# A change to a kernel

A Trainium2 kernel in Tile for eight cores. Each change is traced through the code before it is run; then its result is given, and at the end why.

## The reference

~~~python
import numpy as np
import jax
import jax.numpy as jnp
def _softmax(x, axis=-1):
    return jax.nn.softmax(x, axis=axis)
def _gelu(x):
    return jax.nn.gelu(x, approximate=True)
def _silu(x):
    return jax.nn.silu(x)
def _sigmoid(x):
    return jax.nn.sigmoid(x)
def _layernorm(x, axis=-1, eps=1e-05):
    m = jnp.mean(x, axis=axis, keepdims=True)
    v = jnp.var(x, axis=axis, keepdims=True)
    return (x - m) / jnp.sqrt(v + eps)
def _scatter_add(tgt, idx, src, axis=0):
    return tgt.at[idx].add(src)
def _segment_sum(src, seg, n):
    return jax.ops.segment_sum(src, seg, n)
kernel_name = 'mk_adj_resnorm_d2_adj_r2_95c6bc'
def setup_float32(seed: int=0):
    np.random.seed(seed)
    _w = jnp.asarray
    def _rec_inputs():
        import jax
        import jax.numpy as jnp
        _gk = jax.random.key(0)
        x = -0.0002928 + 1 * jax.random.normal(jax.random.fold_in(_gk, 1), (2048, 512), jnp.float32)
        _a = jax.random.bernoulli(jax.random.fold_in(_gk, 2), 0.00390625, (2048, 2048))
        _a = jnp.logical_or(_a, jnp.swapaxes(_a, -1, -2))
        _a = jnp.logical_or(_a, jnp.eye(2048, dtype=bool))
        _af = _a.astype(jnp.float32)
        adj = _af
        return (x, adj)
    x, adj = _rec_inputs()
    def _L0_gnn_setup():
        import jax, jax.numpy as jnp
        import numpy as np
        N = 2048
        D_IN = 512
        H = 16
        DH = D_IN // H
        ALPHA = 0.2
        MASK_VAL = -65500.0
        key = jax.random.key(0)
        ks = jax.random.split(key, 7)
        x = jax.random.normal(ks[0], (N, D_IN), dtype=jnp.float32)
        adj = jax.random.randint(ks[1], (N, N), 0, 2).astype(jnp.float32)
        s = 1.0 / np.sqrt(D_IN)
        W_seq = jax.random.normal(ks[2], (D_IN, D_IN), dtype=jnp.float32) * s
        a1 = jax.random.normal(ks[3], (DH,), dtype=jnp.float32) / np.sqrt(DH)
        a2 = jax.random.normal(ks[4], (DH,), dtype=jnp.float32) / np.sqrt(DH)
        W_out = jax.random.normal(ks[5], (D_IN, D_IN), dtype=jnp.float32) * s
        b_out = jax.random.normal(ks[6], (D_IN,), dtype=jnp.float32) * 0.01
        return {'x': x, 'adj': adj, 'W_seq': W_seq, 'a1': a1, 'a2': a2, 'W_out': W_out, 'b_out': b_out}
    _L0_gnn_all = _L0_gnn_setup()
    _L0_gnn_in = {k: v for k, v in _L0_gnn_all.items() if k in ('W_seq', 'a1', 'a2', 'W_out', 'b_out')}
    del _L0_gnn_all
    def _L1_gnn_setup():
        import jax, jax.numpy as jnp
        import numpy as np
        N = 4096
        D = 512
        def adjacent_mat(adj):
            adj = adj + jnp.eye(adj.shape[0], dtype=adj.dtype)
            deg = jnp.sum(adj, axis=1)
            dinv = jnp.where(deg > 0, deg ** (-0.5), 0.0).astype(adj.dtype)
            return dinv[:, None] * adj * dinv[None, :]
        key = jax.random.key(0)
        k1, k2 = jax.random.split(key)
        x = jax.random.normal(k1, (N, D), dtype=jnp.float32)
        Coefficient2 = 1e-08 * jnp.ones((N, N), dtype=jnp.float32)
        A = jax.random.uniform(k2, (N, N), dtype=jnp.float32)
        return {'x': x, 'Coefficient2': Coefficient2, 'A': A}
    _L1_gnn_all = _L1_gnn_setup()
    _L1_gnn_in = {k: v for k, v in _L1_gnn_all.items() if k in ()}
    del _L1_gnn_all
    return {'x': x, 'adj': adj, 'L0_gnn_W_seq': _L0_gnn_in['W_seq'], 'L0_gnn_a1': _L0_gnn_in['a1'], 'L0_gnn_a2': _L0_gnn_in['a2'], 'L0_gnn_W_out': _L0_gnn_in['W_out'], 'L0_gnn_b_out': _L0_gnn_in['b_out']}
def reference_float32(x, adj, L0_gnn_W_seq, L0_gnn_a1, L0_gnn_a2, L0_gnn_W_out, L0_gnn_b_out):
    import jax
    import jax.numpy as jnp
    def _L0_gnn_ref(x, adj, W_seq, a1, a2, W_out, b_out):
        import jax, jax.numpy as jnp
        import numpy as np
        N = 2048
        D_IN = 512
        H = 16
        DH = D_IN // H
        ALPHA = 0.2
        MASK_VAL = -65500.0
        seq = (x @ W_seq).reshape(N, H, DH)
        score1 = jnp.einsum('nhd,d->hn', seq, a1)
        score2 = jnp.einsum('nhd,d->hn', seq, a2)
        scores = score1[:, :, None] + score2[:, None, :]
        scores = jax.nn.leaky_relu(scores, negative_slope=ALPHA)
        scores = scores + (1.0 - adj)[None, :, :] * MASK_VAL
        attn = jax.nn.softmax(scores, axis=-1)
        hidden = jnp.einsum('hij,jhd->ihd', attn, seq).reshape(N, D_IN)
        hidden = hidden @ W_out + b_out
        return jax.nn.elu(hidden)
    def _L1_gnn_ref(x, Coefficient2, A):
        import jax, jax.numpy as jnp
        import numpy as np
        N = 4096
        D = 512
        def adjacent_mat(adj):
            adj = adj + jnp.eye(adj.shape[0], dtype=adj.dtype)
            deg = jnp.sum(adj, axis=1)
            dinv = jnp.where(deg > 0, deg ** (-0.5), 0.0).astype(adj.dtype)
            return dinv[:, None] * adj * dinv[None, :]
        A_c = jax.lax.stop_gradient(A)
        adj = adjacent_mat((A_c + A_c.T) * 0.5)
        y = Coefficient2 @ adj
        y = y @ x
        return y
    x = _layernorm(x + _L0_gnn_ref(x, adj, L0_gnn_W_seq, L0_gnn_a1, L0_gnn_a2, L0_gnn_W_out, L0_gnn_b_out), axis=-1)
    x = _layernorm(x + _L1_gnn_ref(x, adj, adj), axis=-1)
    return x
_drawn_inputs = setup_float32
def setup_float32(seed=0):
    import zlib
    import numpy as np
    out = dict(_drawn_inputs(seed))
    spreads = {}
    factors = {}
    for name, (base, spread) in spreads.items():
        noise = np.random.default_rng([zlib.crc32(name.encode()), seed]).standard_normal(out[name].shape)
        drawn = base * np.exp(spread * noise) if base else spread * noise
        out[name] = jnp.asarray(drawn.astype(out[name].dtype))
    for name, factor in factors.items():
        out[name] = (out[name] * factor).astype(out[name].dtype)
    return out
def setup_inputs():
    return {k: jnp.asarray(v).astype(jnp.bfloat16) for k, v in setup_float32(0).items()}
def reference(**inputs):
    out = reference_float32(**{k: v.astype(jnp.float32) for k, v in inputs.items()})
    return jax.tree.map(lambda v: v.astype(jnp.bfloat16), out)
~~~

## The kernel

This version passes the check below.

~~~python
from concourse import mybir
import concourse.bass as bass
from concourse.masks import make_identity
A = mybir.AluOpType
AF = mybir.ActivationFunctionType
BF = mybir.dt.bfloat16
F32 = mybir.dt.float32
AX = mybir.AxisListType
N, D, H, DH = 2048, 512, 16, 32
NI = 256
CLAMP = 40.0
PATTERN = ("CBAA", "CBAB", "CBAA", "CBAB", "CBAA", "CBAB", "CBAC", "CBAA")
def input_shard_spec():
    return {"x": (("core_a", "core_b", "hbm"), None)}
def kernel(tc, ins, outs):
    nc = tc.nc
    x, adj, W, a1, a2, Wo, bo = (ins[k] for k in (
        "x", "adj", "L0_gnn_W_seq", "L0_gnn_a1", "L0_gnn_a2", "L0_gnn_W_out", "L0_gnn_b_out"))
    out = outs[0]
    with (
        tc.sbuf_pool(name="const", bufs=1) as cp,
        tc.sbuf_pool(name="big", bufs=1) as bp,
        tc.sbuf_pool(name="work", bufs=2) as wp,
        tc.sbuf_pool(name="relu", bufs=4) as rp,
        tc.sbuf_pool(name="R", bufs=5) as Rp,
        tc.psum_pool(name="pu", bufs=6) as pu,
        tc.psum_pool(name="pacc", bufs=1) as pacc,
    ):
        pm = pu
        xI = bp.tile([128, 2, 512], BF, name="xI")
        nc.sync.dma_start(out=xI[:], in_=x[:, :].rearrange("(t p) f -> p t f", p=128))
        ab = cp.tile([128, 2, DH], BF, name="ab")
        nc.scalar.dma_start(out=ab[:, 0, :], in_=a1[:].partition_broadcast(128))
        nc.scalar.dma_start(out=ab[:, 1, :], in_=a2[:].partition_broadcast(128))
        Wt = bp.tile([128, 4, 512], BF, name="Wt")
        nc.sync.dma_start(out=Wt[:], in_=W[:, :].rearrange("(t p) f -> p t f", p=128))
        pid = nc.sync.partition_id()
        arow = bp.tile([128, 2, N], BF, name="arow")
        for t in range(2):
            nc.sync.dma_start(out=arow[:, t, :], in_=adj[bass.ds(pid * NI + t * 128, 128), :])
        acl = bp.tile([128, 16, NI], BF, name="acl")
        nc.sync.dma_start(out=acl[:], in_=adj[:, bass.ds(pid * NI, NI)].rearrange("(t p) f -> p t f", p=128))
        ident = cp.tile([128, 128], BF, name="ident")
        make_identity(nc, ident[:])
        ones_bf = cp.tile([128, 128], BF, name="ones_bf")
        nc.vector.memset(ones_bf[:], 1.0)
        mhalf = cp.tile([128, 2], F32, name="mhalf")
        nc.vector.memset(mhalf[:], -0.5)
        Gpad = cp.tile([128, 2, 2, 128], BF, name="Gpad")
        nc.vector.memset(Gpad[:], 0.0)
        nc.vector.memset(Gpad[:].rearrange("p a t (r c) -> p (a t r) c", c=32)[:, :, 4:5], 1.0)
        ohs = cp.tile([128, 5], F32, name="ohs")
        nc.vector.tensor_reduce(out=ohs[:], in_=ident[:].rearrange("p (r c) -> p c r", r=4)[:, 0:5, :], axis=AX.X, op=A.add)
        neg4 = cp.tile([128, 1], F32, name="neg4")
        nc.vector.tensor_scalar(out=neg4[:], in0=ohs[:, 4:5], scalar1=-1.0, scalar2=None, op0=A.mult)
        xT = bp.tile([128, 4, NI], BF, name="xT")
        for kk in range(2):
            pt = pm.tile([128, 2, 256], BF, tag="m")
            for k in range(2):
                for t in range(2):
                    nc.tensor.transpose(pt[:, k, t * 128:(t + 1) * 128], xI[:, t, (2 * kk + k) * 128:(2 * kk + k + 1) * 128], ident[:])
            if kk:
                nc.scalar.copy(xT[:, 2:4, :], pt[:])
            else:
                nc.vector.tensor_copy(xT[:, 0:2, :], pt[:])
        Vown = bp.tile([128, 2, H, DH + 1], BF, name="Vown")
        sc = cp.tile([128, 2, 2, H], F32, name="sc")
        s2c = cp.tile([128, 2, H], F32, name="s2c")
        Fih = cp.tile([128, 2, H], F32, name="Fih")
        GTown = bp.tile([128, NI], BF, name="GTown")
        CT = bp.tile([128, NI], BF, name="CT")
        sq = []
        def scores(a, t):
            pr = wp.tile([128, H, DH], F32, tag="pr", name=f"pr{a}{t}")
            nc.vector.tensor_tensor(out=pr[:], in0=sq[t][:].rearrange("p (h d) -> p h d", h=H),
                                    in1=ab[:, a, :].unsqueeze(1).to_broadcast([128, H, DH]), op=A.mult)
            nc.vector.tensor_reduce(out=sc[:, a, t, :], in_=pr[:], axis=AX.X, op=A.add)
            nc.scalar.activation(Gpad[:, a, t, :].rearrange("p (r c) -> p r c", c=32)[:, :, 0:4],
                                 sc[:, a, t, :].rearrange("p (r q) -> p r q", r=4), AF.Exp, scale=0.8)
        def padT(a, dst):
            pt = pm.tile([128, 256], BF, tag="m", name=f"padT{a}")
            for t in range(2):
                nc.tensor.transpose(pt[:, t * 128:(t + 1) * 128], Gpad[:, a, t, :], ident[:])
            nc.scalar.copy(dst, pt[:])
        for t in range(2):
            ps = pm.tile([128, 512], F32, tag="m", name=f"seq{t}")
            for k in range(4):
                nc.tensor.matmul(ps[:], lhsT=xT[:, k, t * 128:(t + 1) * 128], rhs=Wt[:, k, :], start=(k == 0), stop=(k == 3))
            sq.append(ps)
            scores(1, t)
            nc.vector.tensor_scalar(out=s2c[:, t, :], in0=sc[:, 1, t, :], scalar1=CLAMP, scalar2=-CLAMP, op0=A.min, op1=A.max)
            nc.scalar.activation(Fih[:, t, :], s2c[:, t, :], AF.Exp, scale=0.2)
            nc.vector.tensor_tensor(out=Vown[:, t, :, 0:DH], in0=ps[:].rearrange("p (h d) -> p h d", h=H),
                                    in1=Fih[:, t, :].unsqueeze(2).to_broadcast([128, H, DH]), op=A.mult)
            nc.scalar.copy(Vown[:, t, :, DH], Fih[:, t, :])
        padT(1, GTown[:])
        GT = bp.tile([128, 8, NI], BF, name="GT")
        V = bp.tile([128, 2, 8, H * (DH + 1)], BF, name="V")
        Z = bp.tile([128, 2, 8, 512], BF, name="Z")
        Y = bp.tile([128, 2, 8, 512], BF, name="Y")
        O = bp.tile([128, 2, 8, 512], BF, name="O")
        cc_cm = tc.collective(replica_groups=[list(range(8))], shared_outs=[GT[:], V[:], Z[:], Y[:], O[:]], sems=9)
        with cc_cm as cc:
            sm = cc.sems
            cc.remote_dma_broadcast_einops(GT[:], GTown[:], remote_sem=sm[0], repeat="R p f -> S p R f")
            for t in range(2):
                cc.remote_dma_broadcast_einops(V[:, t], Vown[:, t].rearrange("p h d -> p (h d)"), remote_sem=sm[1 + t], repeat="R p f -> S p R f")
            for t in range(2):
                scores(0, t)
            padT(0, CT[:])
            rhsA = bp.tile([128, 4, NI], BF, name="rhsA")
            for q in range(4):
                rhs_done = nc.vector.tensor_scalar(out=rhsA[:, q, :], in0=CT[:], scalar1=ohs[:, q:q + 1], scalar2=neg4[:], op0=A.mult, op1=A.add)
            adjT = bp.tile([128, 16, NI], BF, name="adjT")
            SumT = bp.tile([128, 16, NI], BF, name="SumT")
            for j4 in range(4):
                pt = pm.tile([128, 4, 256], BF, tag="m", name=f"at{j4}")
                for jj in range(4):
                    for t in range(2):
                        nc.tensor.transpose(pt[:, jj, t * 128:(t + 1) * 128], arow[:, t, (4 * j4 + jj) * 128:(4 * j4 + jj + 1) * 128], ident[:])
                if j4 % 2:
                    nc.vector.tensor_copy(adjT[:, 4 * j4:4 * j4 + 4, :], pt[:])
                else:
                    nc.scalar.copy(adjT[:, 4 * j4:4 * j4 + 4, :], pt[:])
            for j4 in range(4):
                nc.vector.tensor_tensor(out=SumT[:, 4 * j4:4 * j4 + 4, :], in0=acl[:, 4 * j4:4 * j4 + 4, :], in1=adjT[:, 4 * j4:4 * j4 + 4, :], op=A.add)
            cc.wait_inc(sm[0], 16, acquire=[GT[:]])
            for t in range(2):
                cc.wait_inc(sm[1 + t], 16, acquire=[V[:, t]])
            Wot = bp.tile([128, 4, 512], BF, name="Wot")
            brow = cp.tile([1, 512], BF, name="brow")
            for d in (nc.sync.dma_start(out=Wot[:], in_=Wo[:, :].rearrange("(t p) f -> p t f", p=128)),
                      nc.sync.dma_start(out=brow[:], in_=bo[:].unsqueeze(0))):
                tc.add_manual_dep(d.ins, rhs_done.ins.name, mybir.DependencyInfo(mybir.DependencyClass.Sync, mybir.DependencyReason.DATA), reason="late load")
            x1 = bp.tile([128, 2, 512], F32, name="x1")
            zown = bp.tile([128, 2, 512], BF, name="zown")
            dz = bp.tile([128, 2, 512], F32, name="dz")
            yown = bp.tile([128, 2, 512], BF, name="yown")
            oown = bp.tile([128, 2, 512], BF, name="oown")
            def layernorm(dst, src):
                st = wp.tile([128, 6], F32, tag="st")
                nc.vector.bn_stats(out=st[:], in_=src)
                mv = wp.tile([128, 2], F32, tag="mv")
                nc.vector.bn_aggr(out=mv[:], in_=st[:])
                rs = wp.tile([128, 1], F32, tag="rs")
                nc.vector.tensor_scalar(out=rs[:], in0=mv[:, 1:2], scalar1=1e-5, scalar2=None, op0=A.add)
                nc.gpsimd.tensor_tensor(out=rs[:], in0=rs[:], in1=mhalf[:, 0:1], op=A.pow)
                nc.vector.tensor_scalar(out=dst, in0=src, scalar1=mv[:, 0:1], scalar2=rs[:], op0=A.subtract, op1=A.mult)
            steps = [(t, j) for t in range(2) for j in range(16)]
            accs, Rs, rls, banks = {}, {}, {}, {}
            hns = {}
            def rank(s):
                t, j = steps[s]
                tt, c = divmod(j, 8)
                banks[s] = [pu.tile([128, 512], F32, tag="m", name=f"u{s}_{r}") for r in range(4)]
                for r in range(4):
                    nc.tensor.matmul(banks[s][r][:].rearrange("p (q i) -> p q i", q=4),
                                     lhsT=GT[32 * r:32 * r + 32, c, tt * 128:(tt + 1) * 128],
                                     rhs=rhsA[32 * r:32 * r + 32, :, t * 128:(t + 1) * 128], start=True, stop=True)
            def mask_of(s):
                t, j = steps[s]
                tt, c = divmod(j, 8)
                return adjT[:, 2 * c + tt, t * 128:(t + 1) * 128]
            def mask4(s, n=4):
                return mask_of(s).unsqueeze(1).to_broadcast([128, n, 128])
            def slot(s, r):
                tiles = Rs[s]
                return tiles[r][:] if r < 2 else tiles[2][:, 4 * (r - 2):4 * (r - 2) + 4, :]
            def weights(s):
                kinds = PATTERN[s % len(PATTERN)]
                Rs[s] = [Rp.tile([128, 4, 128], BF, tag="R0", name=f"R{s}_0"), Rp.tile([128, 4, 128], BF, tag="R1", name=f"R{s}_1"),
                         Rp.tile([128, 8, 128], BF, tag="R2", name=f"R{s}_2")]
                r0 = rp.tile([128, 4, 128], BF, tag="r0", name=f"rl{s}_0")
                r2 = rp.tile([128, 8, 128], BF, tag="r2", name=f"rl{s}_2")
                rls[s] = [r0[:], None, r2[:, 0:4, :], r2[:, 4:8, :], r2]
                for r in range(4):
                    uv = banks[s][r][:].rearrange("p (q i) -> p q i", q=4)
                    if kinds[r] == "B":
                        nc.vector.scalar_tensor_tensor(out=slot(s, r), in0=uv, scalar=0.0, in1=mask4(s), op0=A.max, op1=A.mult)
                    else:
                        nc.scalar.activation(rls[s][r], uv, AF.Relu)
                        if kinds[r] == "C":
                            nc.gpsimd.tensor_tensor(out=slot(s, r), in0=rls[s][r], in1=mask4(s), op=A.mult)
            def masks(s):
                kinds = PATTERN[s % len(PATTERN)]
                if kinds[2:] == "AA":
                    nc.vector.tensor_tensor(out=Rs[s][2][:], in0=rls[s][4][:], in1=mask4(s, 8), op=A.mult)
                    return
                for r in range(4):
                    if kinds[r] == "A":
                        nc.vector.tensor_tensor(out=slot(s, r), in0=rls[s][r], in1=mask4(s), op=A.mult)
            def attend(s):
                t, j = steps[s]
                tt, c = divmod(j, 8)
                if j == 0:
                    accs[t] = pacc.tile([128, 2, 512], F32, tag="acc", name=f"acc{t}")
                acc = accs[t]
                for k in range(2):
                    nc.tensor.matmul(acc[:, k, 0:264], lhsT=mask_of(s), rhs=V[:, tt, c, k * 264:(k + 1) * 264],
                                     start=(j == 0), stop=False)
                for h in (4, 5, 6, 7, 8, 9, 10, 11, 12, 13, 14, 15, 0, 1, 2, 3):
                    k, hh = divmod(h, 8)
                    nc.tensor.matmul(acc[:, k, hh * 33:hh * 33 + 33], lhsT=slot(s, h // 4)[:, h % 4, :],
                                     rhs=V[:, tt, c, h * 33:h * 33 + 33],
                                     start=False, stop=(j == 15 and h in (15, 3)))
            dinv = cp.tile([128, 2], F32, name="dinv")
            hdinv = cp.tile([128, 2], F32, name="hdinv")
            deg = cp.tile([128, 2], F32, name="deg")
            gpos = cp.tile([128, 2], F32, name="gpos")
            def degrees():
                for t in range(2):
                    ps = pm.tile([128, 1], F32, tag="m")
                    for jt in range(16):
                        nc.tensor.matmul(ps[:], lhsT=SumT[:, jt, t * 128:(t + 1) * 128], rhs=ones_bf[:, 0:1], start=(jt == 0), stop=(jt == 15))
                    nc.vector.tensor_scalar(out=deg[:, t:t + 1], in0=ps[:], scalar1=0.5, scalar2=1.0, op0=A.mult, op1=A.add)
                nc.vector.tensor_scalar(out=gpos[:], in0=deg[:], scalar1=0.0, scalar2=None, op0=A.is_gt)
                nc.vector.tensor_scalar(out=deg[:], in0=deg[:], scalar1=1e-30, scalar2=None, op0=A.max)
                nc.gpsimd.tensor_tensor(out=dinv[:], in0=deg[:], in1=mhalf[:], op=A.pow)
            def degrees2():
                nc.vector.tensor_scalar(out=degs[:, :, 0], in0=gpos[:], scalar1=-1e30, scalar2=1e30, op0=A.mult, op1=A.add)
                nc.vector.tensor_tensor(out=degs[:, :, 0], in0=degs[:, :, 0], in1=deg[:], op=A.max)
                nc.vector.tensor_tensor(out=dinv[:], in0=dinv[:], in1=gpos[:], op=A.mult)
                nc.vector.tensor_scalar(out=hdinv[:], in0=dinv[:], scalar1=0.5, scalar2=None, op0=A.mult)
            hids, hTs, es, pss, accs_sb, mvs, rss = {}, {}, {}, {}, {}, {}, {}
            degs = cp.tile([128, 2, 2], F32, name="degs")
            nc.vector.memset(degs[:], 1.0)
            def evac(t):
                accs_sb[t] = a_sb = wp.tile([128, H, DH + 1], F32, tag="accsb", name=f"accsb{t}")
                for b in range(2):
                    nc.scalar.copy(a_sb[:, 8 * b:8 * b + 8, :], accs[t][:, b, 0:264].rearrange("p (h d) -> p h d", h=8))
            def norm(t):
                rec = wp.tile([128, H], F32, tag="rec")
                hids[t] = hid = wp.tile([128, H, DH], BF, tag="hid", name=f"hid{t}")
                if t in accs_sb:
                    nc.vector.reciprocal(rec[:], accs_sb[t][:, :, DH])
                    nc.vector.tensor_tensor(out=hid[:], in0=accs_sb[t][:, :, 0:DH], in1=rec[:].unsqueeze(2).to_broadcast([128, H, DH]), op=A.mult)
                    return
                for b in range(2):
                    av = accs[t][:, b, 0:264].rearrange("p (h d) -> p h d", h=8)
                    nc.vector.reciprocal(rec[:, 8 * b:8 * b + 8], av[:, :, DH])
                    nc.vector.tensor_tensor(out=hid[:, 8 * b:8 * b + 8, :], in0=av[:, :, 0:DH],
                                            in1=rec[:, 8 * b:8 * b + 8].unsqueeze(2).to_broadcast([128, 8, DH]), op=A.mult)
            def bias(t):
                pss[t] = ps = pm.tile([128, 512], F32, tag="m", name=f"wo{t}")
                nc.tensor.matmul(ps[:], lhsT=ones_bf[0:1, :], rhs=brow[:], start=True, stop=False)
            def hidT(t):
                hTs[t] = hT = wp.tile([128, 4, 128], BF, tag="hT", name=f"hT{t}")
                hv = hids[t][:].rearrange("p h d -> p (h d)")
                for b in range(2):
                    pt = pm.tile([128, 2, 128], BF, tag="m", name=f"ht{t}{b}")
                    for d in range(2):
                        nc.tensor.transpose(pt[:, d, :], hv[:, (2 * b + d) * 128:(2 * b + d + 1) * 128], ident[:])
                    nc.scalar.copy(hT[:, 2 * b:2 * b + 2, :], pt[:])
            def wout(t):
                ps = pss[t]
                for dt in range(4):
                    nc.tensor.matmul(ps[:], lhsT=hTs[t][:, dt, :], rhs=Wot[:, dt, :], start=False, stop=(dt == 3))
                es[t] = e = wp.tile([128, 512], F32, tag="e", name=f"e{t}")
                nc.scalar.activation(e[:], ps[:], AF.Exp)
            def resid(t):
                e, ps = es[t], pss[t]
                nc.vector.scalar_tensor_tensor(out=e[:], in0=e[:], scalar=1.0, in1=xI[:, t, :], op0=A.min, op1=A.add)
                nc.vector.scalar_tensor_tensor(out=e[:], in0=ps[:], scalar=0.0, in1=e[:], op0=A.max, op1=A.add)
                st = wp.tile([128, 6], F32, tag="st")
                nc.vector.bn_stats(out=st[:], in_=e[:])
                mvs[t] = mv = wp.tile([128, 2], F32, tag="mv", name=f"mv{t}")
                nc.vector.bn_aggr(out=mv[:], in_=st[:])
                rss[t] = rs = wp.tile([128, 2], F32, tag="rs2", name=f"rs2_{t}")
                nc.vector.tensor_scalar(out=rs[:], in0=degs[:, t, :], scalar1=mv[:, 1:2], scalar2=None, op0=A.mult)
                nc.vector.scalar_tensor_tensor(out=rs[:], in0=degs[:, t, :], scalar=1e-5, in1=rs[:], op0=A.mult, op1=A.add)
                nc.gpsimd.tensor_tensor(out=rs[:], in0=rs[:], in1=mhalf[:], op=A.pow)
            def send_z(t):
                e, mv, rs = es[t], mvs[t], rss[t]
                nc.vector.tensor_scalar(out=zown[:, t, :], in0=e[:], scalar1=mv[:, 0:1], scalar2=rs[:, 0:1], op0=A.subtract, op1=A.mult)
                cc.remote_dma_broadcast_einops(Z[:, t], zown[:, t, :], remote_sem=sm[3 + t], repeat="R p f -> S p R f")
            def keep_x1(t):
                e, mv, rs = es[t], mvs[t], rss[t]
                nc.vector.tensor_scalar(out=x1[:, t, :], in0=e[:], scalar1=mv[:, 0:1], scalar2=rs[:, 1:2], op0=A.subtract, op1=A.mult)
                nc.vector.tensor_scalar(out=dz[:, t, :], in0=zown[:, t, :], scalar1=dinv[:, t:t + 1], scalar2=None, op0=A.mult)
            ET = mybir.EngineType
            LAG = 3
            with tc.manual_schedule(engines={ET.PE, ET.DVE, ET.Activation, ET.Pool}):
                for s in range(32 + LAG):
                    if s < 32:
                        rank(s)
                    if s >= LAG:
                        attend(s - LAG)
                    if s < 32:
                        weights(s)
                    if 1 <= s < 33:
                        masks(s - 1)
                    if s == 6:
                        degrees()
                    if s == 9:
                        degrees2()
                    if s == 15 + LAG:
                        evac(0)
                    if s == 16 + LAG:
                        norm(0)
                    if s == 17 + LAG:
                        bias(0)
                        hidT(0)
                    if s == 18 + LAG:
                        wout(0)
                    if s == 19 + LAG:
                        resid(0)
                    if s == 21 + LAG:
                        send_z(0)
                    if s == 23 + LAG:
                        keep_x1(0)
                bias(1)
                norm(1)
                hidT(1)
                wout(1)
                resid(1)
                send_z(1)
                keep_x1(1)
                def propagate(pss, lhs, src, tt):
                    for t in range(2):
                        for r in range(8):
                            nc.tensor.matmul(pss[t][:], lhsT=lhs[:, 2 * r + tt, t * 128:(t + 1) * 128], rhs=src[:, tt, r, :],
                                             start=(tt == 0 and r == 0), stop=(tt == 1 and r == 7))
                ps = [pm.tile([128, 512], F32, tag="m", name=f"y1_{t}") for t in range(2)]
                for tt in range(2):
                    cc.wait_inc(sm[3 + tt], 16, acquire=[Z[:, tt]])
                    propagate(ps, SumT, Z, tt)
                for t in range(2):
                    nc.vector.scalar_tensor_tensor(out=yown[:, t, :], in0=ps[t][:], scalar=hdinv[:, t:t + 1], in1=dz[:, t, :], op0=A.mult, op1=A.add)
                    cc.remote_dma_broadcast_einops(Y[:, t], yown[:, t, :], remote_sem=sm[5 + t], repeat="R p f -> S p R f")
                ps = [pm.tile([128, 512], F32, tag="m", name=f"y2_{t}") for t in range(2)]
                for tt in range(2):
                    cc.wait_inc(sm[5 + tt], 16, acquire=[Y[:, tt]])
                    propagate(ps, adjT, Y, tt)
                for t in range(2):
                    e = wp.tile([128, 512], F32, tag="e", name=f"f{t}")
                    nc.vector.tensor_tensor(out=e[:], in0=ps[t][:], in1=x1[:, t, :], op=A.add)
                    layernorm(oown[:, t, :], e[:])
                    cc.remote_dma_broadcast_einops(O[:, t], oown[:, t, :], remote_sem=sm[7 + t], repeat="R p f -> S p R f")
            for t in range(2):
                cc.wait_inc(sm[7 + t], 16, acquire=[O[:, t]])
        ov = out[:, :].rearrange("(r t p) f -> t p r f", t=2, p=128)
        for t in range(2):
            nc.sync.dma_start(out=ov[t], in_=O[:, t])
~~~

## The check

Each version is built for the chip and then run in the instruction-level simulator with its race detector on. The run must end, and the outputs must be finite and agree with the reference within bounds. A version can fail by a data race, a semaphore race, a deadlock, NaN or inf, wrong values, a read of memory that it has not written, or a refusal by the build. The simulator fills memory that was never written with NaN and refuses most reads of bytes that still belong to an earlier tile. Tile gives a tile its slot at its first write; tiles of one tag take their slots in the order in which the code first writes them, while other ready work may be reordered; a deadlock over slots is found when the kernel is built. The race detector takes semaphore waits and drains, with what follows from them, as order. Queue order serves between TensorE's matmuls and transposes, except in the row-tile case below; on another engine it does not order a compute instruction's write after an earlier compute instruction's read, whatever the distance. It also counts as data races, when nothing orders them, two engines on one PSUM bank and 32-partition quadrant, reads included; two matmuls from different row tiles of one tiling mode into one bank and quadrant; and two Pool instructions in which different Q7 cores both read or both write the same 16 partitions, the cores being counted from each operand's start partition. A wait on an engine's compute instruction covers its earlier compute instructions. Most reads of SBUF or PSUM bytes last written under another tensor's name are refused, padding included.

## Change 1, to the kernel above

~~~diff
--- before.py
+++ after.py
@@ -9,6 +9,8 @@
 N, D, H, DH = 2048, 512, 16, 32
 NI = 256
 CLAMP = 40.0
+LIMIT = 40.0
+VW = H * (DH + 1)
 PATTERN = ("CBAA", "CBAB", "CBAA", "CBAB", "CBAA", "CBAB", "CBAC", "CBAA")
 def input_shard_spec():
     return {"x": (("core_a", "core_b", "hbm"), None)}
@@ -23,6 +25,7 @@
         tc.sbuf_pool(name="work", bufs=2) as wp,
         tc.sbuf_pool(name="relu", bufs=4) as rp,
         tc.sbuf_pool(name="R", bufs=5) as Rp,
+        tc.sbuf_pool(name="exact", bufs=1) as xp,
         tc.psum_pool(name="pu", bufs=6) as pu,
         tc.psum_pool(name="pacc", bufs=1) as pacc,
     ):
@@ -63,8 +66,10 @@
                 nc.scalar.copy(xT[:, 2:4, :], pt[:])
             else:
                 nc.vector.tensor_copy(xT[:, 0:2, :], pt[:])
-        Vown = bp.tile([128, 2, H, DH + 1], BF, name="Vown")
-        sc = cp.tile([128, 2, 2, H], F32, name="sc")
+        U16 = mybir.dt.uint16
+        Vown = bp.tile([128, 2, VW + 2 * H], U16, name="Vown")
+        s1 = cp.tile([128, 2, H], F32, name="s1")
+        sc = {0: [s1[:, t, :] for t in range(2)], 1: [Vown[:, t, VW:].bitcast(F32) for t in range(2)]}
         s2c = cp.tile([128, 2, H], F32, name="s2c")
         Fih = cp.tile([128, 2, H], F32, name="Fih")
         GTown = bp.tile([128, NI], BF, name="GTown")
@@ -74,9 +79,9 @@
             pr = wp.tile([128, H, DH], F32, tag="pr", name=f"pr{a}{t}")
             nc.vector.tensor_tensor(out=pr[:], in0=sq[t][:].rearrange("p (h d) -> p h d", h=H),
                                     in1=ab[:, a, :].unsqueeze(1).to_broadcast([128, H, DH]), op=A.mult)
-            nc.vector.tensor_reduce(out=sc[:, a, t, :], in_=pr[:], axis=AX.X, op=A.add)
+            nc.vector.tensor_reduce(out=sc[a][t], in_=pr[:], axis=AX.X, op=A.add)
             nc.scalar.activation(Gpad[:, a, t, :].rearrange("p (r c) -> p r c", c=32)[:, :, 0:4],
-                                 sc[:, a, t, :].rearrange("p (r q) -> p r q", r=4), AF.Exp, scale=0.8)
+                                 sc[a][t].rearrange("p (r q) -> p r q", r=4), AF.Exp, scale=0.8)
         def padT(a, dst):
             pt = pm.tile([128, 256], BF, tag="m", name=f"padT{a}")
             for t in range(2):
@@ -88,14 +93,15 @@
                 nc.tensor.matmul(ps[:], lhsT=xT[:, k, t * 128:(t + 1) * 128], rhs=Wt[:, k, :], start=(k == 0), stop=(k == 3))
             sq.append(ps)
             scores(1, t)
-            nc.vector.tensor_scalar(out=s2c[:, t, :], in0=sc[:, 1, t, :], scalar1=CLAMP, scalar2=-CLAMP, op0=A.min, op1=A.max)
+            nc.vector.tensor_scalar(out=s2c[:, t, :], in0=sc[1][t], scalar1=CLAMP, scalar2=-CLAMP, op0=A.min, op1=A.max)
             nc.scalar.activation(Fih[:, t, :], s2c[:, t, :], AF.Exp, scale=0.2)
-            nc.vector.tensor_tensor(out=Vown[:, t, :, 0:DH], in0=ps[:].rearrange("p (h d) -> p h d", h=H),
+            Vh = Vown[:, t, 0:VW].bitcast(BF).rearrange("p (h d) -> p h d", h=H)
+            nc.vector.tensor_tensor(out=Vh[:, :, 0:DH], in0=ps[:].rearrange("p (h d) -> p h d", h=H),
                                     in1=Fih[:, t, :].unsqueeze(2).to_broadcast([128, H, DH]), op=A.mult)
-            nc.scalar.copy(Vown[:, t, :, DH], Fih[:, t, :])
+            nc.scalar.copy(Vh[:, :, DH], Fih[:, t, :])
         padT(1, GTown[:])
         GT = bp.tile([128, 8, NI], BF, name="GT")
-        V = bp.tile([128, 2, 8, H * (DH + 1)], BF, name="V")
+        V = bp.tile([128, 2, 8, VW + 2 * H], U16, name="V")
         Z = bp.tile([128, 2, 8, 512], BF, name="Z")
         Y = bp.tile([128, 2, 8, 512], BF, name="Y")
         O = bp.tile([128, 2, 8, 512], BF, name="O")
@@ -104,7 +110,7 @@
             sm = cc.sems
             cc.remote_dma_broadcast_einops(GT[:], GTown[:], remote_sem=sm[0], repeat="R p f -> S p R f")
             for t in range(2):
-                cc.remote_dma_broadcast_einops(V[:, t], Vown[:, t].rearrange("p h d -> p (h d)"), remote_sem=sm[1 + t], repeat="R p f -> S p R f")
+                cc.remote_dma_broadcast_einops(V[:, t], Vown[:, t], remote_sem=sm[1 + t], repeat="R p f -> S p R f")
             for t in range(2):
                 scores(0, t)
             padT(0, CT[:])
@@ -149,6 +155,8 @@
             steps = [(t, j) for t in range(2) for j in range(16)]
             accs, Rs, rls, banks = {}, {}, {}, {}
             hns = {}
+            def vh(tt, c, h):
+                return V[:, tt, c, 0:VW].bitcast(BF)[:, h * 33:h * 33 + 33]
             def rank(s):
                 t, j = steps[s]
                 tt, c = divmod(j, 8)
@@ -196,12 +204,12 @@
                     accs[t] = pacc.tile([128, 2, 512], F32, tag="acc", name=f"acc{t}")
                 acc = accs[t]
                 for k in range(2):
-                    nc.tensor.matmul(acc[:, k, 0:264], lhsT=mask_of(s), rhs=V[:, tt, c, k * 264:(k + 1) * 264],
+                    nc.tensor.matmul(acc[:, k, 0:264], lhsT=mask_of(s), rhs=V[:, tt, c, k * 264:(k + 1) * 264].bitcast(BF),
                                      start=(j == 0), stop=False)
                 for h in (4, 5, 6, 7, 8, 9, 10, 11, 12, 13, 14, 15, 0, 1, 2, 3):
                     k, hh = divmod(h, 8)
                     nc.tensor.matmul(acc[:, k, hh * 33:hh * 33 + 33], lhsT=slot(s, h // 4)[:, h % 4, :],
-                                     rhs=V[:, tt, c, h * 33:h * 33 + 33],
+                                     rhs=vh(tt, c, h),
                                      start=False, stop=(j == 15 and h in (15, 3)))
             dinv = cp.tile([128, 2], F32, name="dinv")
             hdinv = cp.tile([128, 2], F32, name="hdinv")
@@ -221,6 +229,17 @@
                 nc.vector.tensor_tensor(out=degs[:, :, 0], in0=degs[:, :, 0], in1=deg[:], op=A.max)
                 nc.vector.tensor_tensor(out=dinv[:], in0=dinv[:], in1=gpos[:], op=A.mult)
                 nc.vector.tensor_scalar(out=hdinv[:], in0=dinv[:], scalar1=0.5, scalar2=None, op0=A.mult)
+            okc = cp.tile([1, 1], mybir.dt.int32, name="okc")
+            def guard():
+                big = wp.tile([128, 2], F32, tag="big")
+                nc.vector.tensor_reduce(out=big[:, 0:1], in_=V[:, :, :, VW:].bitcast(F32), axis=AX.XYZ, op=A.max, apply_absolute_value=True)
+                nc.vector.tensor_reduce(out=big[:, 1:2], in_=s1[:], axis=AX.XY, op=A.max, apply_absolute_value=True)
+                ok = wp.tile([128, 2], BF, tag="ok")
+                nc.vector.tensor_scalar(out=ok[:], in0=big[:], scalar1=LIMIT, scalar2=None, op0=A.is_le)
+                ps = pm.tile([1, 1], F32, tag="m", name="okps")
+                for k in range(2):
+                    nc.tensor.matmul(ps[:], lhsT=ok[:, k:k + 1], rhs=ones_bf[:, 0:1], start=(k == 0), stop=(k == 1))
+                nc.vector.tensor_copy(okc[:], ps[:])
             hids, hTs, es, pss, accs_sb, mvs, rss = {}, {}, {}, {}, {}, {}, {}
             degs = cp.tile([128, 2, 2], F32, name="degs")
             nc.vector.memset(degs[:], 1.0)
@@ -228,15 +247,53 @@
                 accs_sb[t] = a_sb = wp.tile([128, H, DH + 1], F32, tag="accsb", name=f"accsb{t}")
                 for b in range(2):
                     nc.scalar.copy(a_sb[:, 8 * b:8 * b + 8, :], accs[t][:, b, 0:264].rearrange("p (h d) -> p h d", h=8))
-            def norm(t):
+            def exact(t):
+                acc = accs[1]
+                id32 = xp.tile([128, 128], F32, name=f"id32{t}", tag="id32")
+                nc.vector.tensor_copy(id32[:], ident[:])
+                off = xp.tile([128, N], BF, name=f"off{t}", tag="off")
+                nc.vector.tensor_scalar(out=off[:], in0=arow[:, t, :], scalar1=-1.0, scalar2=None, op0=A.add)
+                for h in range(H):
+                    u = xp.tile([128, N], F32, name=f"xu{t}{h}", tag="xu")
+                    f = xp.tile([128, N], F32, name=f"xf{t}{h}", tag="xf")
+                    for q in range(4):
+                        ps = pm.tile([128, 512], F32, tag="m", name=f"xs{t}{h}{q}")
+                        for k in range(4):
+                            c, tt = divmod(4 * q + k, 2)
+                            nc.tensor.matmul(ps[:, k * 128:(k + 1) * 128],
+                                             lhsT=V[:, tt, c, VW + 2 * h:VW + 2 * h + 2].bitcast(F32).to_broadcast([128, 128]), rhs=id32[:],
+                                             start=True, stop=True)
+                        cols = slice(q * 512, (q + 1) * 512)
+                        nc.vector.tensor_scalar(out=u[:, cols], in0=ps[:], scalar1=s1[:, t, h:h + 1], scalar2=None, op0=A.add)
+                        nc.vector.tensor_scalar(out=f[:, cols], in0=ps[:], scalar1=CLAMP, scalar2=-CLAMP, op0=A.min, op1=A.max)
+                    nc.vector.scalar_tensor_tensor(out=u[:], in0=u[:], scalar=0.2, in1=u[:], op0=A.mult, op1=A.max)
+                    nc.vector.scalar_tensor_tensor(out=u[:], in0=off[:], scalar=65500.0, in1=u[:], op0=A.mult, op1=A.add)
+                    mx = wp.tile([128, 1], F32, tag="xm", name=f"xm{t}{h}")
+                    nc.vector.tensor_reduce(out=mx[:], in_=u[:], axis=AX.X, op=A.max)
+                    nc.vector.tensor_scalar(out=u[:], in0=u[:], scalar1=mx[:], scalar2=None, op0=A.subtract)
+                    nc.vector.scalar_tensor_tensor(out=u[:], in0=f[:], scalar=-0.2, in1=u[:], op0=A.mult, op1=A.add)
+                    w = [Rp.tile([128, 8, 128], BF, tag="R2", name=f"xw{t}{h}{b}") for b in range(2)]
+                    for b in range(2):
+                        nc.scalar.activation(w[b][:].rearrange("p k i -> p (k i)"), u[:, b * 1024:(b + 1) * 1024], AF.Exp)
+                    for q in range(4):
+                        pt = pm.tile([128, 4, 128], BF, tag="m", name=f"xt{t}{h}{q}")
+                        for k in range(4):
+                            nc.tensor.transpose(pt[:, k, :], w[q // 2][:, 4 * (q % 2) + k, :], ident[:])
+                        wT = Rp.tile([128, 4, 128], BF, tag="R0", name=f"xwT{t}{h}{q}")
+                        nc.vector.tensor_copy(wT[:], pt[:])
+                        for k in range(4):
+                            c, tt = divmod(4 * q + k, 2)
+                            nc.tensor.matmul(acc[:, h // 8, (h % 8) * 33:(h % 8) * 33 + 33], lhsT=wT[:, k, :],
+                                             rhs=vh(tt, c, h), start=(q == 0 and k == 0), stop=(q == 3 and k == 3))
+            def norm(t, psum=False):
                 rec = wp.tile([128, H], F32, tag="rec")
                 hids[t] = hid = wp.tile([128, H, DH], BF, tag="hid", name=f"hid{t}")
-                if t in accs_sb:
+                if not psum:
                     nc.vector.reciprocal(rec[:], accs_sb[t][:, :, DH])
                     nc.vector.tensor_tensor(out=hid[:], in0=accs_sb[t][:, :, 0:DH], in1=rec[:].unsqueeze(2).to_broadcast([128, H, DH]), op=A.mult)
                     return
                 for b in range(2):
-                    av = accs[t][:, b, 0:264].rearrange("p (h d) -> p h d", h=8)
+                    av = accs[1][:, b, 0:264].rearrange("p (h d) -> p h d", h=8)
                     nc.vector.reciprocal(rec[:, 8 * b:8 * b + 8], av[:, :, DH])
                     nc.vector.tensor_tensor(out=hid[:, 8 * b:8 * b + 8, :], in0=av[:, :, 0:DH],
                                             in1=rec[:, 8 * b:8 * b + 8].unsqueeze(2).to_broadcast([128, 8, DH]), op=A.mult)
@@ -269,9 +326,10 @@
                 nc.vector.tensor_scalar(out=rs[:], in0=degs[:, t, :], scalar1=mv[:, 1:2], scalar2=None, op0=A.mult)
                 nc.vector.scalar_tensor_tensor(out=rs[:], in0=degs[:, t, :], scalar=1e-5, in1=rs[:], op0=A.mult, op1=A.add)
                 nc.gpsimd.tensor_tensor(out=rs[:], in0=rs[:], in1=mhalf[:], op=A.pow)
-            def send_z(t):
+            def make_z(t):
                 e, mv, rs = es[t], mvs[t], rss[t]
                 nc.vector.tensor_scalar(out=zown[:, t, :], in0=e[:], scalar1=mv[:, 0:1], scalar2=rs[:, 0:1], op0=A.subtract, op1=A.mult)
+            def send_z(t):
                 cc.remote_dma_broadcast_einops(Z[:, t], zown[:, t, :], remote_sem=sm[3 + t], repeat="R p f -> S p R f")
             def keep_x1(t):
                 e, mv, rs = es[t], mvs[t], rss[t]
@@ -304,15 +362,31 @@
                         wout(0)
                     if s == 19 + LAG:
                         resid(0)
+                    if s == 12:
+                        guard()
                     if s == 21 + LAG:
-                        send_z(0)
+                        make_z(0)
                     if s == 23 + LAG:
                         keep_x1(0)
+            okv = nc.values_load(okc[0:1, 0:1], min_val=0, max_val=256)
+            with tc.If(okv < 256):
+                exact(0)
+                norm(0, True)
+                bias(0)
+                hidT(0)
+                wout(0)
+                resid(0)
+                make_z(0)
+                keep_x1(0)
+                exact(1)
+            with tc.manual_schedule(engines={ET.PE, ET.DVE, ET.Activation, ET.Pool}):
+                send_z(0)
                 bias(1)
-                norm(1)
+                norm(1, True)
                 hidT(1)
                 wout(1)
                 resid(1)
+                make_z(1)
                 send_z(1)
                 keep_x1(1)
                 def propagate(pss, lhs, src, tt):
~~~

### Trace

1. The diff, hunk by hunk.
- `LIMIT` and `VW = 528` are added.
- Pool `exact` (bufs 1) is added, with tags id32, off, xu, xf.
- `Vown` becomes uint16 [128,2,560]. `sc` becomes a dict: `s1` for a=0, the last 32 uint16 of each `Vown` row seen as 16 F32 for a=1.
- `scores`, the clamp, `Vh` and the ones-column copy follow that layout. `V` becomes uint16 [128,2,8,560], and its broadcast sends `Vown[:, t]` whole.
- `vh` and the matmuls of `attend` read bitcast views.
- `guard` is new: tags big, ok, one "m" PSUM tile, `okc` int32. `exact` is new.
- `norm` gains `psum`. `send_z` is split into `make_z` and `send_z`.
- The tail gets `values_load`, `tc.If`, and a second manual section.

2. Layout of `Vown`. A row is 560 × 2 = 1120 bytes. The tail begins at byte 1056 = 4 × 264, and t=1 adds 1120 = 4 × 280, so both F32 views are 4-byte aligned. `in_=pr[:]` reduces [128,16,32] to 16 F32, which is 64 bytes, exactly the tail. The head is 16 × 33 BF: 32 columns per head by `out=Vh[:, :, 0:DH]`, column 32 by `nc.scalar.copy(Vh[:, :, DH], ...)`. Does any byte leave unwritten in the broadcast? 1056 + 64 = 1120, so none. The readers of the tail (Gpad's Exp and the clamp) follow the reduce through tile tracking on the same tile name.

3. Broadcast. `V[:, t]` is [128,8,560] and `Vown[:, t]` [128,560]; "R p f -> S p R f" matches, both uint16. `sm[1 + t]` is still waited with 16 and `acquire=[V[:, t]]`, so semaphore counts are unchanged.

4. Views of `V`. For h=0 the slice is 0:33, for h=7 231:264, for h=15 495:528, all inside 528. The mask matmul with k=1 reads 264:528. Element starts such as 33 are 2-byte aligned, enough for BF by the Trainium skill's SBUF page. lhsT and rhs stay BF.

5. SBUF space, in bytes per partition, 32-byte padding.
- big: 2048 (xI) + 4096 (Wt) + 8192 (arow) + 8192 (acl) + 2048 (xT) + 2240 (Vown) + 1024 (GTown, CT) + 4096 (GT) + 17920 (V) + 49152 (Z, Y, O) + 2048 (rhsA) + 16384 (adjT, SumT) + 4096 (Wot) + 4096 (x1) + 2048 (zown) + 4096 (dz) + 4096 (yown, oown) = 135872.
- work: pr 2048, accsb 2112, rec 64, hid 1024, hT 1024, e 2048, and seven small tags of 32, so 8544; twice is 17088.
- relu: 3072 × 4 = 12288. R: 4096 × 5 = 20480. exact: 512 + 4096 + 8192 + 8192 = 20992.
- const: 128 + 256 + 256 + 32 + 1024 + 64 + 384 (s1, s2c, Fih) + 1024 (brow) + 192 (dinv, hdinv, deg, gpos, okc, degs) = 3360.
The sum is 210080. The Trainium skill's SBUF page gives about 208 KiB usable, which leaves about 2,700. The printed tiles fit; any scratch the collective helper takes is not printed.

6. PSUM. "m" has 6 one-bank tiles, `acc` takes 2: eight banks. `okps` at s=12 is first written after `rank(12)`. Can it block? Banks of step 12 are released by `weights(12)`, already issued on DVE and ACT before `guard`, while earlier banks went with step 11. The matmuls for `okps` depend only on `big` and `ok`, which do not depend on step 13. No cycle; `degrees()` at s=6 has the same shape of demand with its own releases.

7. `guard` operands. `V[:, :, :, VW:].bitcast(F32)` is [128,2,8,16], reduced over XYZ into [128,1] F32. `s1[:]` is [128,2,16] over XY; its writers are the two `scores(0, t)` calls, long before. `ok` is 0 or 1 in BF. The two matmuls are M=1, N=1 with start on k=0 and stop on k=1: 128 + 128 = 256. The output is read by DVE on partition 0 only, cast to int32 in SBUF. `max_val=256` covers the count. V was acquired before, so its writes are ordered.

8. Which branch runs? x is near unit normal, `W_seq` scaled by 1/sqrt(512), so seq is about unit; a1 and a2 have norm about 1. Scores of order 1, a handful at most, lie far under 40. `okv` is 256, so `okv < 256` is false and the body is skipped.

9. Does the skip leave something unwritten that is read later? After the If the reads are `zown`, `dz`, `x1` for t=0, all written in the loop by `make_z(0)` at s=24 and `keep_x1(0)` at s=26, and `accs[1]`, written by `attend` through s=34. Tiles rebound inside the If (`hids[0]`, `hTs[0]`, `pss[0]`, `es[0]`, `mvs[0]`, `rss[0]`) have no later reader. Python's `accs` dict keeps acc1 as index 1.

10. `norm(1, True)` reads `accs[1]` in PSUM as the removed fall-through did. `norm(0)` at s=19 takes `accs_sb[0]` from `evac(0)` at s=18. `acc1` is first written at s=19 by `attend(16)` with bufs=1, after `evac(0)` issued, so the slot is free of a cycle.

11. Moved send. Z[:, 0] now goes out after the If and before `bias(1)`. Its wait `sm[3]` still sees one broadcast. No collective call sits inside the If, so a core taking a different branch would not miss an increment.

12. `exact`, built though skipped. The lhsT `V[..., VW + 2h : VW + 2h + 2].bitcast(F32)` is [128,1] stretched to 128 columns, rhs `id32` F32; both fp32, output 128 fp32 columns per k. Four starts in one bank touch disjoint columns and no later accumulation follows in them. Transposes write BF with a BF identity. For `acc`, each head's chain of 16 finishes before the next head's start, so cleared bits hurt nothing. DVE instructions take at most one PSUM tensor. Slot use: per head two R2 of 5, R0 one per q, one `xs` or `xt` at a time: each has its reader issued next, so no slot cycle shows. Max column q=3, k=3: 4·3+3 = 15 gives c=7, tt=1, in range. Program order of blocks (2c+tt) agrees with `adjT`.

13. Race of `okc`: is the register load ordered after the DVE copy? The load names `okc[0:1, 0:1]`, a tile read, so Tile emits the wait. Pool's pow ops span 128 partitions from partition 0 on both sides, so no cross-core pair arises. The repeated explicit names (`wo0`, `e0`) come from calling `bias(0)` and `wout(0)` twice; the builder's treatment of them is not printed.

14. Weighing. No data race, semaphore miscount, slot cycle or unwritten read follows from the printed lines. The riskiest new access is the F32 view of the gathered tail in `guard`, closed by `cc.wait_inc(sm[1 + t], 16, acquire=[V[:, t]])` and the full 1120-byte write of `Vown`. What remains is a refusal by the build, from the margin of about 2,700 bytes or the control-flow construction, and neither is shown to occur. The forecast is that the version passes.

Verdict before the run: it passes the check (chance of passing: 75 in 100).

### Result

The version passed the check.

## Why change 1 passed

A near version produced NaN or inf:

~~~text
concourse.bass_interp.WorkerFailure: Worker process crashed during simulation: 2 (exit code 1), 3 (exit code 1), 4 (exit code 1)
Worker 2 raised bass_rust.NonfiniteError: Vown_161 has 9 nan elements, 0.01255580357142857%
(The other workers' errors are in this exception's `raised`, and on stderr.)
~~~

From that version to this one (the hunks that bear on the fault; 3 others are left out):

~~~diff
--- before.py
+++ after.py
@@ -67,5 +67,6 @@
             else:
                 nc.vector.tensor_copy(xT[:, 0:2, :], pt[:])
-        Vown = bp.tile([128, 2, VW + 2 * H], BF, name="Vown")
+        U16 = mybir.dt.uint16
+        Vown = bp.tile([128, 2, VW + 2 * H], U16, name="Vown")
         s1 = cp.tile([128, 2, H], F32, name="s1")
         sc = {0: [s1[:, t, :] for t in range(2)], 1: [Vown[:, t, VW:].bitcast(F32) for t in range(2)]}
@@ -95,5 +96,5 @@
             nc.vector.tensor_scalar(out=s2c[:, t, :], in0=sc[1][t], scalar1=CLAMP, scalar2=-CLAMP, op0=A.min, op1=A.max)
             nc.scalar.activation(Fih[:, t, :], s2c[:, t, :], AF.Exp, scale=0.2)
-            Vh = Vown[:, t, 0:VW].rearrange("p (h d) -> p h d", h=H)
+            Vh = Vown[:, t, 0:VW].bitcast(BF).rearrange("p (h d) -> p h d", h=H)
             nc.vector.tensor_tensor(out=Vh[:, :, 0:DH], in0=ps[:].rearrange("p (h d) -> p h d", h=H),
                                     in1=Fih[:, t, :].unsqueeze(2).to_broadcast([128, H, DH]), op=A.mult)
@@ -101,5 +102,5 @@
         padT(1, GTown[:])
         GT = bp.tile([128, 8, NI], BF, name="GT")
-        V = bp.tile([128, 2, 8, VW + 2 * H], BF, name="V")
+        V = bp.tile([128, 2, 8, VW + 2 * H], U16, name="V")
         Z = bp.tile([128, 2, 8, 512], BF, name="Z")
         Y = bp.tile([128, 2, 8, 512], BF, name="Y")
~~~

The change puts F32 scores into the last 32 two-byte elements of each `Vown` row and sends them with the BF weights. An F32 number cut into two halves gives a low half of arbitrary mantissa bits. Read as bf16, such a half can have all exponent bits set, which is NaN unless its seven mantissa bits are all zero (then it is inf), although the F32 number is finite.

The near version declared `Vown = bp.tile([128, 2, VW + 2 * H], BF, name="Vown")`. Its run stopped with "Vown_161 has 9 nan elements, 0.01255580357142857%". Nine over that percentage gives 71680 = 128 × 560, one `Vown[:, t]` of the broadcast, tail included. So the finiteness check looked at the source under the tile's own dtype; the message does not name the instruction, and the broadcast is the likely place.

The passing version declares `Vown` and `V` with `U16`, where no pattern is NaN, and views the head with `.bitcast(BF)` and the tail with `.bitcast(F32)`. The bytes sent are the same, so the cause is the checker's view of the dtype, a rule taken from the message.

The other risk closes too: `guard` reads `V[:, :, :, VW:].bitcast(F32)` after `acquire=[V[:, t]]`, and each row's 1056 + 64 = 1120 bytes are written before sending.

On a chip. No chip run of this version is shown, and a pass in the simulator leaves that open.

The trace in hindsight. The forecast was right, but the trace never tested the decisive point. Steps 2 and 3 settled layout and "both uint16" without asking why the dtype is uint16; the reason is the finiteness check on the broadcast source.

Step 5's counts hold. In its const line `ab` is 128, `ident` and `ones_bf` 256 each, `mhalf` 32, `Gpad` 2 × 2 × 128 × 2 = 1024, and `ohs` with `neg4` 64; with the named terms that adds to 3360. Its "seven small tags" are st, mv, rs, big, ok, xm, rs2: seven.

The pass settles the doubts on space and on repeated names in steps 5 and 13. Step 8's branch rested on an estimate of the scores.

To carry over. When F32 bits are packed into a tile that a broadcast sends, check which dtype the tile is declared with: a finiteness check under bf16 can report NaN for halves of finite F32 numbers.
